# A change to a kernel

A Trainium2 kernel in raw Bass. Each change is traced through the code before it is run; then its result is given, and at the end why.

## The inputs

From the reference program:

~~~python
kernel_name = 'mk_seq_postln_d1_jaxref_r4_10acc4'
_drawn_inputs = setup_inputs
def setup_inputs(seed: int=0):
    np.random.seed(seed)
    _w = jnp.asarray
    def _L0_attn_setup():
        import jax, jax.numpy as jnp
        import numpy as np
        D_MODEL = 256
        D_STATE = 16
        D_CONV = 4
        EXPAND = 2
        D_INNER = EXPAND * D_MODEL
        DT_RANK = D_MODEL // 16
        BATCH = 4
        SEQ = 512
        key = jax.random.key(seed)
        ks = jax.random.split(key, 9)
        s = lambda k, shape, sc: jax.random.normal(k, shape, jnp.float32) * sc
        x = s(ks[0], (BATCH, SEQ, D_MODEL), 1.0)
        W_in = s(ks[1], (2 * D_INNER, D_MODEL), D_MODEL ** (-0.5))
        conv_w = s(ks[2], (D_INNER, D_CONV), D_CONV ** (-0.5))
        conv_b = s(ks[3], (D_INNER,), 0.02)
        W_xproj = s(ks[4], (DT_RANK + 2 * D_STATE, D_INNER), D_INNER ** (-0.5))
        W_dt = s(ks[5], (D_INNER, DT_RANK), DT_RANK ** (-0.5))
        b_dt = jax.random.uniform(ks[6], (D_INNER,), jnp.float32, -4.0, -1.0)
        A_log = jnp.log(jnp.tile(jnp.arange(1, D_STATE + 1, dtype=jnp.float32), (D_INNER, 1)))
        D_skip = jnp.ones((D_INNER,), jnp.float32)
        W_out = s(ks[7], (D_MODEL, D_INNER), D_INNER ** (-0.5))
        return dict(x=x, W_in=W_in, conv_w=conv_w, conv_b=conv_b, W_xproj=W_xproj, W_dt=W_dt, b_dt=b_dt, A_log=A_log, D_skip=D_skip, W_out=W_out)
    _L0_attn_in = _L0_attn_setup()
    def _L0_ffn_setup():
        import jax, jax.numpy as jnp
        import numpy as np
        DIM = 256
        HIDDEN = 768
        SCALE = 1.0 / 127.0
        def _dequant(w_int, dtype):
            return w_int.astype(dtype) * jnp.asarray(SCALE, dtype)
        key = jax.random.key(seed)
        k_x, k_g, k_u, k_d = jax.random.split(key, 4)
        x = jax.random.normal(k_x, (4, 512, DIM), dtype=jnp.float32)
        w_gate = jax.random.randint(k_g, (HIDDEN, DIM), -127, 128, dtype=jnp.int32)
        w_up = jax.random.randint(k_u, (HIDDEN, DIM), -127, 128, dtype=jnp.int32)
        w_down = jax.random.randint(k_d, (DIM, HIDDEN), -127, 128, dtype=jnp.int32)
        return {'x': x, 'w_gate': w_gate, 'w_up': w_up, 'w_down': w_down}
    _L0_ffn_in = _L0_ffn_setup()
    _d = {'L0_attn_x': _L0_attn_in['x'], 'L0_attn_W_in': _L0_attn_in['W_in'], 'L0_attn_conv_w': _L0_attn_in['conv_w'], 'L0_attn_conv_b': _L0_attn_in['conv_b'], 'L0_attn_W_xproj': _L0_attn_in['W_xproj'], 'L0_attn_W_dt': _L0_attn_in['W_dt'], 'L0_attn_b_dt': _L0_attn_in['b_dt'], 'L0_attn_A_log': _L0_attn_in['A_log'], 'L0_attn_D_skip': _L0_attn_in['D_skip'], 'L0_attn_W_out': _L0_attn_in['W_out'], 'L0_ffn_w_gate': _L0_ffn_in['w_gate'], 'L0_ffn_w_up': _L0_ffn_in['w_up'], 'L0_ffn_w_down': _L0_ffn_in['w_down']}
    _x0 = _d['L0_attn_x']
    _d['L0_attn_x'] = jax.random.normal(jax.random.fold_in(jax.random.key(seed), 1), (8, 1024, 256), dtype=_x0.dtype)
    del _x0
    return _d
def setup_inputs(seed=0):
    import zlib
    import numpy as np
    out = dict(_drawn_inputs(seed))
    spreads = {'L0_attn_D_skip': (1.0, 0.2)}
    factors = {'L0_attn_conv_b': 4.852}
    for name, (base, spread) in spreads.items():
        noise = np.random.default_rng([zlib.crc32(name.encode()), seed]).standard_normal(out[name].shape)
        drawn = base * np.exp(spread * noise) if base else spread * noise
        out[name] = jnp.asarray(drawn.astype(out[name].dtype))
    for name, factor in factors.items():
        out[name] = (out[name] * factor).astype(out[name].dtype)
    return out
~~~

## The kernel

This version passes the check below. Parts that the changes do not touch are left out, as marked.

~~~python
from contextlib import ExitStack
import concourse.bass as bass
from concourse import mybir
P = 128
T = 512
TB = T // P
TS = 32
HTS = 8
DECAYS = 3
HS = 3
DM = 256
DI = 512
CB = DI // P
N = 16
R = 16
KW = 4
# ... lines 17 to 29 left out
PE_SIDE = {
    (0, 1): [("sum", 14)], (0, 3): [("z", 0)], (1, 1): [("sum", 15), ("z", 1), ("turn", 3)],
    (1, 3): [("xi", 0)], (2, 1): [("z", 2), ("sum", 0)], (2, 3): [("out", 0)], (3, 1): [("xi", 1)],
    (3, 3): [("out", 1), ("z", 3), ("sum", 1), ("xi", 2)], (4, 2): [("sum", 2)], (5, 0): [("xi", 3)],
# ... lines 34 to 42 left out
ACT_SIDE = {
    (0, 0): [("hT", 60), ("hT", 61)], (0, 2): [("hT", 62), ("hT", 63)], (1, 0): [("hT", 0)],
    (1, 1): [("hT", 1), ("y", 3), ("z", 0)], (1, 2): [("z", 1)], (2, 0): [("hT", 2), ("hT", 3)],
    (2, 2): [("hT", 4), ("xi", 0), ("z", 2), ("hT", 5)], (2, 3): [("hT", 6)], (3, 0): [("hT", 7)],
    (3, 1): [("log", 1)], (3, 2): [("hT", 8), ("hT", 9)], (3, 3): [("xi", 1)], (4, 1): [("sz", 0), ("sz", 1)],
    (4, 2): [("z", 3)], (4, 3): [("hT", 10)], (5, 0): [("hT", 11), ("hT", 12)],
    (5, 1): [("hT", 13), ("hT", 14)],
    (5, 3): [("hT", 15), ("hT", 16), ("xi", 2), ("xi", 3), ("hT", 17), ("x1T", 0), ("hT", 18), ("x1T", 1)],
# ... lines 51 to 70 left out
POOL_SIDE = {
    (3, 0): [("gate", 3), ("diag", 1)], (3, 1): [("std", 1)], (4, 1): [("diag", 2)], (5, 0): [("diag", 3)],
    (5, 1): [("std", 0)], (6, 0): [("heads", 0)], (7, 1): [("dtu", 1)], (12, 1): [("gate", 0)],
    (15, 0): [("gate", 1)], (15, 1): [("gate", 2), ("dtu", 0), ("diag", 0)],
}
PE_FIRST = {
    (0, 3): [("xi", 0)], (1, 1): [("z", 0)], (1, 3): [("xi", 1)], (2, 2): [("z", 1)], (2, 3): [("xi", 2)],
    (3, 0): [("sum", 0)], (3, 1): [("sum", 1)], (3, 3): [("sum", 2)], (4, 2): [("z", 2)], (5, 0): [("z", 3)],
    (5, 2): [("sum", 3), ("xi", 3)], (7, 0): [("sum", 4)], (7, 1): [("sum", 5), ("xproj", 0)],
# ... lines 80 to 84 left out
ACT_FIRST = {
    (0, 0): [("log", 1)], (0, 2): [("xi", 0)], (1, 0): [("hT", 0)], (1, 1): [("hT", 1), ("z", 0)],
    (2, 0): [("hT", 2), ("hT", 3), ("xi", 1)], (2, 1): [("hT", 4)], (2, 2): [("hT", 5)],
    (2, 3): [("hT", 6), ("sz", 0), ("z", 1)], (3, 1): [("hT", 7), ("xi", 2)], (3, 2): [("hT", 8), ("hT", 9)],
# ... lines 89 to 91 left out
    (7, 1): [("xi", 3), ("u", 0), ("sz", 1), ("u", 1), ("hT", 23), ("hT", 24), ("u", 2), ("sz", 2), ("hT", 25), ("u", 3), ("sz", 3)],
# ... lines 93 to 108 left out
POOL_FIRST = {
    (3, 0): [("first_diag", 0), ("first_diag", 1)], (3, 1): [("first_diag", 2)], (5, 1): [("first_diag", 3)],
    (7, 0): [("dtu", 1)], (8, 0): [("heads", 0)], (11, 1): [("gate", 0)], (14, 0): [("gate", 1)],
# ... lines 112 to 177 left out
HEAD = ("xi", "xproj", "dt")
TAIL = ("out", "x1T", "gate", "up", "down")
class Chunk:
# ... lines 181 to 188 left out
    def index(self):
        return 2 * self.row + self.half
    def count(self, per, i):
        return self.row * (2 * per) + (self.half * per + i)
    def tokens(self):
        return self.row * (2 * T) + self.half * T
def wait(eng, sem, value):
    if not isinstance(value, int) or value > 0:
        eng.wait_ge(sem, value)
# ... lines 198 to 214 left out
    what, i = item
    if what in TAIL or item == ("turn", CB - 1):
        return kind != "first"
    return what not in HEAD or kind != "last"
# ... lines 219 to 225 left out
    before = [item for at in sorted(PE_FIRST) for item in PE_FIRST[at] if item[0] in HEAD]
# ... lines 227 to 233 left out
def mamba_ffn(nc, x, xT, W_inT, conv_w, conv_b, W_xT, W_dtT, b_dt, A_log, D_skip, W_outT,
# ... lines 235 to 239 left out
    with ExitStack() as ctx:
# ... lines 241 to 244 left out
        def sem(name):
            return ctx.enter_context(nc.semaphore(name))
# ... lines 247 to 253 left out
        cw = sb("cw", [P, CB, KW])
# ... lines 255 to 261 left out
        eps = sb("eps", [P, TB])
        minus = sb("minus", [P, TB])
# ... lines 264 to 266 left out
        xi = sb("xi", [P, CB, KW - 1 + T])
# ... lines 268 to 276 left out
        drive = sb("drive", [P, 4, 2, T])
        h = sb("h", [P, HS, T + LAPS, 4])
        hT = sb("hT", [P, HTS, T])
        yt = sb("yt", [P, T])
        yg = sb("yg", [P, CB, T])
        hid = sb("hid", [P, HB - CB, T])
        stats = sb("stats", [P, 2, TB, 6])
        mv = sb("mv", [P, 2, TB, 2])
        var = sb("var", [P, 2, TB])
        rstd = sb("rstd", [P, 2, TB])
        shift = sb("shift", [P, 2, TB])
        spare_g = sb("spare_g", [P, TB])
        spare_f = sb("spare_f", [P, 1])
        tp = [pb(f"tp{i}") for i in range(2)]
        yb = pb("yb")
        ring = [pb(f"ring{i}") for i in range(RING)]
        decay = [pb(f"decay{i}") for i in range(DECAYS)]
        def hidden_block(m):
            return xi[:, m, KW - 1:] if m < CB else hid[:, m - CB, :]
        def conv_steps(k, i):
            steps = k.count(CB * (KW - 1), i)
            return steps if steps <= (CB - 1) * (KW - 1) else steps - (KW - 1)
        def first_taps(tap):
            return h[:, HS - 1, tap * TS:(tap + 1) * TS, :].rearrange("p t s -> p (t s)")
        def bank(k, what, i):
            return ring[place[what, i, k.index] % RING]
        end_banks = [ring[len(order) % RING], ring[(len(order) + 1) % RING]] + decay
        end_order = [("out", 0), ("out", 1), ("turn", CB - 1), ("x1T", 0)]
        for s in range(2):
            if s == 1:
                end_order.append(("x1T", 1))
            for p in range(HB // 2):
                end_order += [("gate", p, s), ("up", p, s)]
        end_order += [("down", tb) for tb in range(TB)]
        end_place = {product: n for n, product in enumerate(end_order)}
        def end_bank(n):
            return end_banks[n % len(end_banks)]
        def of_half(k, s):
            return xt[:, (k.parity + 1) % 2, :, s * T // 2:(s + 1) * T // 2]
        def hidden_pair(p, s):
            tokens = slice(s * T // 2, (s + 1) * T // 2)
            if 2 * p < CB:
                return xi[:, 2 * p:2 * p + 2, slice(KW - 1 + tokens.start, KW - 1 + tokens.stop)]
            return hid[:, 2 * p - CB:2 * p - CB + 2, tokens]
        l_in = [sem("l_in0"), sem("l_in1")]; l_cv = sem("l_cv"); l_w = sem("l_w"); l_xt = [sem("l_xt0"), sem("l_xt1")]; l_res = sem("l_res")
        st_bc = sem("st_bc"); l_c = [sem(f"l_c{g}") for g in range(4)]; l_b = [sem(f"l_b{g}") for g in range(4)]
        st_out = sem("st_out")
        p_t = sem("p_t"); p_y = sem("p_y"); p_xi = sem("p_xi"); p_z = sem("p_z"); p_x = sem("p_x")
        p_dt = sem("p_dt"); p_turn = sem("p_turn"); p_out = sem("p_out"); p_x1T = sem("p_x1T")
        p_gate = sem("p_gate"); p_up = sem("p_up"); p_down = sem("p_down")
# ... lines 327 to 337 stand in the diff
        e_n = sem("e_n"); e_var = sem("e_var"); e_std = sem("e_std"); e_o = sem("e_o")
        f_mn = sem("f_mn"); f_e = sem("f_e"); f_ln = sem("f_ln"); f_dt = sem("f_dt"); f_dtu = sem("f_dtu"); f_diag = sem("f_diag"); f_conv = sem("f_conv"); f_b = sem("f_b"); f_dr = sem("f_dr")
        conv_loads = [
            (cw[:, :, :], conv_w.rearrange("(a p) n -> p a n", p=P)),
            (cbias[:, :], conv_b),
        ]
        loads = [
            (w_x[:, :, :], W_xT.rearrange("(a p) n -> p a n", p=P)),
            (w_dt[0:R, :], W_dtT),
            (bdt[:, :], b_dt),
            (a_neg[:, :, :], A_log.rearrange("(a p) n -> p a n", p=P)),
            (dsk[:, :], D_skip),
            (w_out[:, :, :], W_outT.rearrange("(a p) n -> p a n", p=P)),
            (w_g[:, :, :].bitcast(I32), w_gT.rearrange("(a p) n -> p a n", p=P)),
            (w_u[:, :, :].bitcast(I32), w_uT.rearrange("(a p) n -> p a n", p=P)),
            (w_d[:, :, :].bitcast(I32), w_dT.rearrange("(a p) n -> p a n", p=P)),
        ]
        ALL_LOADED = 16 * (1 + len(loads))
        SETUP_V = 4
        block = ctx.enter_context(nc.Block())
        @block.sync
        def _(eng):
            def load_xt(k):
                eng.dma_start(xt[:, k.parity, :, :],
                              xT[:, bass.ds(k.tokens(), T)].rearrange("(a p) t -> p a t", p=P))\
                   .then_inc(l_xt[k.parity], 16)
            def spread_bc(k, with_b=False):
                wait(eng, a_dbl, k.count(2, 2))
                eng.dma_start(bc_dram, dbl[R:R + 2 * N, :]).then_inc(st_bc, 16)
                wait(eng, st_bc, k.count(16, 16))
                for g in range(4):
                    if with_b:
                        if g == 0:
                            src = bc_dram[0:2, :].rearrange("(o n) t -> o n t", o=1)
                            eng.dma_start(b_all[:, 0:2, :], src.to_broadcast([P, 2, T])).then_inc(f_b, 16)
                            src = bc_dram[2:4, :].rearrange("(o n) t -> o n t", o=1)
                            eng.dma_start(b_all[:, 2:4, :], src.to_broadcast([P, 2, T])).then_inc(l_b[0], 16)
                        else:
                            load_b(g)
                    for s in range(4):
                        eng.dma_start(c_col[s:P - 3 + s:4, g, :], bc_dram[N + 4 * g + s, :].rearrange("(b t) -> t b", t=TS),
                                      allow_slow_non_contiguous=True).then_inc(l_c[g], 16)
            def load_b(g):
                src = bc_dram[4 * g:4 * g + 4, :].rearrange("(o n) t -> o n t", o=1)
                eng.dma_start(b_all[:, 4 * g:4 * g + 4, :], src.to_broadcast([P, 4, T]))\
                   .then_inc(l_b[g], 16)
            def store(k):
                wait(eng, a_o, k.count(4, 4))
                eng.dma_start(out[bass.ds(k.tokens(), T), :].rearrange("(a p) d -> p a d", p=P),
                              res[:, k.parity, :, :]).then_inc(st_out, 16)
# ... lines 388 to 392 left out
            def chunk(k, tail, head, more, late=True):
# ... lines 394 to 397 left out
                if head:
# ... lines 399 to 405 left out
                if head:
# ... lines 407 to 410 left out
            for part, done in ((slice(0, P), l_in[0]), (slice(P, DI), l_in[1]), (slice(DI, 2 * DI), l_w)):
                eng.dma_start(w_in[:, :, part], W_inT[:, part].rearrange("(a p) n -> p a n", p=P)).then_inc(done, 16)
                if part.start == 0:
# ... lines 414 to 416 left out
            for dst, src in loads:
                eng.dma_start(dst, src).then_inc(l_w, 16)
            load_xt(Chunk(0, 1))
            spread_bc(Chunk(0, 0), with_b=True)
            for half in range(2):
                chunk(Chunk(0, half), half == 1, True, True, False)
            for row in range(1, ROWS - 1):
                for half in range(2):
                    chunk(Chunk(row, half), True, True, True)
            for half in range(2):
                chunk(Chunk(ROWS - 1, half), True, half == 0, False)
            kl = Chunk(ROWS - 1, 1)
            load_res(kl)
            store(kl + -1)
            for done, blocks in ((2, slice(0, 2)), (3, slice(2, 3)), (4, slice(3, 4))):
                eng.wait_ge(e_o, done)
                eng.dma_start(out[kl.tokens() + blocks.start * P:kl.tokens() + blocks.stop * P, :]
                              .rearrange("(a p) d -> p a d", p=P), res[:, kl.parity, blocks, :]).then_inc(st_out, 16)
            eng.wait_ge(st_out, (2 * ROWS + 2) * 16)
        @block.gpsimd
        def _(eng):
            tt = nc.gpsimd.tensor_tensor
            def drive_unit(k, j, first=False):
                cb, n = j // 8, 2 * (j % 8)
                wait(eng, v_h, k.count(STEPS, 2 * (j - 4) + 2))
                if first and j == 0:
                    eng.wait_ge(f_b, 16)
                    eng.wait_ge(f_dtu, 1)
                    tt(drive[:, 0, 0, :], dtu[:, 0, :], b_all[:, 0, :], ALU.mult).then_inc(f_dr, 1)
                    tt(drive[:, 0, 1, :], dtu[:, 0, :], b_all[:, 1, :], ALU.mult).then_inc(g_dr, 1)
                    return
                if cb == 0 and (n == 2 if first and n < 4 else n % 4 == 0):
                    wait(eng, l_b[n // 4], k.count(16, 16))
                if first and j == 4:
                    eng.wait_ge(v_dt, 1)
                    tt(dtu[:, 1, :], dt[:, 1, :], u[:, 0, 1, :], ALU.mult).then_inc(f_dtu, 1)
                if first and j == 8:
                    eng.wait_ge(f_dtu, 2)
                elif j % 16 == 0:
                    wait(eng, g_dtu, k.count(2, j // 16 + 1))
                src = dtu[:, cb, :].rearrange("p (o t) -> p o t", o=1).to_broadcast([P, 2, T])
                tt(drive[:, j % 4, :, :], src, b_all[:, n:n + 2, :], ALU.mult).then_inc(g_dr, 1)
            def diagonals(k, g):
                wait(eng, l_c[g], k.count(64, 64))
                wait(eng, p_y, k.count(64, -64 + 4 * (12 + g) + 4))
                mask = of_token[:, :].rearrange("p (o t) -> p o t", o=1).to_broadcast([P, N, TS])
                col = c_col[:, g, :].rearrange("p (b o) -> p b o", o=1).to_broadcast([P, N, TS])
                tt(diag_c[:, g, :, :], mask, col, ALU.mult).then_inc(g_dc, 1)
            def gate_y(k, cb):
# ... lines 466 to 480 stand in the diff
                wait(eng, g_dr, k.count(32, -32 + 16 * (half + 1)))
                tt(dtu[:, two, :], dt[:, two, :], u[:, k.parity, two, :], ALU.mult).then_inc(g_dtu, 1)
            def scale_and_shift(k, norm):
                wait(eng, (v_s1, v_s2)[norm], k.count(8, 8))
                wait(eng, (v_x1, a_o)[norm], k.count(4, 0))
                tt(var[:, norm, :], mv[:, norm, :, 1], eps[:, :], ALU.add).then_inc(g_n[norm], 1)
                tt(shift[:, norm, :], mv[:, norm, :, 0], minus[:, :], ALU.mult).then_inc(g_n[norm], 1)
                eng.wait_ge(g_n[norm], k.count(4, 1))
                tt(rstd[:, norm, :], var[:, norm, :], half_neg[:, :], ALU.pow).then_inc(g_n[norm], 1)
                eng.wait_ge(g_n[norm], k.count(4, 3))
                tt(shift[:, norm, :], shift[:, norm, :], rstd[:, norm, :], ALU.mult).then_inc(g_n[norm], 1)
            def item(k, what, i, tail, head, late, first):
                if what == "end_std":
                    scale_and_shift(k + -1, 1)
                if what == "gate":
                    if i < CB - 1:
                        gate_y(k, i)
                    elif not first:
                        gate_y(k + -1, i)
                if what == "std" and (late if i else tail):
                    scale_and_shift(k + (-2 if i else -1), i)
                if what == "first_diag":
                    diagonals(k, i)
                if what == "diag" and i == 0 and head:
# ... lines 505 to 512 stand in the diff
                    if i == 1:
                        dt_times_u(k, 1)
            def side(k, q, j, tail, head, late, first):
                kind = kind_of(k.index, 2 * ROWS)
                for what, i in table_of(kind, POOL_SIDE, POOL_FIRST, POOL_LAST).get((q, j), []):
                    item(k, what, i, tail, head, late, first)
            def chunk(k, tail, head, late=True, first=False):
                side(k, 0, -1, tail, head, late, first)
                for q in range(QUADS):
                    for j in range(2):
                        drive_unit(k, 2 * q + j, first)
                        side(k, q, j, tail, head, late, first)
            nc.gpsimd.memset(w_dt[:, :], 0.0).then_inc(g_zero, 1)
            nc.gpsimd.memset(dbl[:, :], 0.0).then_inc(g_zero, 1)
            nc.gpsimd.memset(hT[:, 0, :], 0.0).then_inc(g_zero, 1)
            nc.gpsimd.memset(ident[:, :], 0.0).then_inc(g_set, 1)
            nc.gpsimd.memset(half_neg[:, :], -0.5).then_inc(g_set, 1)
            nc.gpsimd.memset(eps[:, :], EPS).then_inc(g_set, 1)
            nc.gpsimd.memset(minus[:, :], -1.0).then_inc(g_set, 1)
            nc.gpsimd.memset(of_token[:, :], 1.0).then_inc(g_set, 1)
            eng.wait_ge(g_set, 5)
            nc.gpsimd.affine_select(out=ident[:, :], in_=ident[:, :], compare_op=ALU.not_equal, fill=1.0,
                                    base=0, pattern=[[-1, P]], channel_multiplier=1).then_inc(g_set, 1)
            eng.wait_ge(g_set, 6)
            for base, sign in ((0, 1), (3, -1)):
                nc.gpsimd.affine_select(out=of_token[:, :], in_=of_token[:, :], compare_op=ALU.is_ge,
                                        fill=0.0, base=base, pattern=[[-4 * sign, TS]],
# ... lines 540 to 551 stand in the diff
            for row in range(1, ROWS - 1):
                for half in range(2):
                    chunk(Chunk(row, half), True, True)
            for half in range(2):
                chunk(Chunk(ROWS - 1, half), True, half == 0)
            kl = Chunk(ROWS - 1, 1)
            for what, i in POOL_END:
                item(kl, what, i, True, False, True, False)
            for step, (norm, first, last) in enumerate(((0, 0, 2), (0, 2, 4), (1, 0, 1), (1, 1, 2), (1, 2, 3), (1, 3, 4))):
                eng.wait_ge(e_var, step + 1)
                tt(rstd[:, norm, first:last], var[:, norm, first:last], half_neg[:, first:last], ALU.pow).then_inc(e_std, 1)
        @block.scalar
        def _(eng):
            act = nc.scalar.activation
            def decay_step(k, i, first=False):
                cb, n = i // N, i % N
                wait(eng, v_h, k.count(STEPS, decay_before(k.parity, i) + 1))
                if first and i == 0:
                    eng.wait_ge(f_dt, 1)
                elif i % 32 == 0 or first and i == N:
                    wait(eng, v_dt, k.count(2, i // 32 + 1))
                act(decay[decay_slot(k.parity, i)][:, :], dt[:, cb, :], ACT.Exp,
                    scale=a_neg[:, cb, n:n + 1]).then_inc(a_da, 1)
            def evacuate(k, g):
                wait(eng, p_t, k.count(64, g + 1))
                wait(eng, p_y, k.count(64, g - HTS + 1))
# ... lines 578 to 584 stand in the diff
                act(acc[:, cb, :], bank(k, "xi", cb)[:, :], ACT.Identity, scale=cw[:, cb, KW - 1:KW],
                    bias=cbias[:, cb:cb + 1]).then_inc(a_xi, 1)
                act(xi[:, cb, KW - 1:], bank(k, "xi", cb)[:, :], ACT.Copy).then_inc(a_xi, 1)
            def copy_z(k, cb):
                wait(eng, p_z, k.count(4, cb + 1))
                wait(eng, g_y, k.count(4, cb - 3))
                act(sz[:, cb, :], bank(k, "z", cb)[:, :], ACT.Copy).then_inc(a_z, 1)
            def copy_y(k, cb):
                wait(eng, p_y, k.count(64, 16 * (cb + 1)))
                wait(eng, p_turn, k.count(4, cb))
                act(yt[:, :], yb[:, :], ACT.Copy).then_inc(a_y, 1)
            def silu_u(k, cb):
                wait(eng, v_conv, conv_steps(k, 3 * (cb + 1)))
                wait(eng, v_y, k.count(4, -4))
                act(u[:, k.parity, cb, :], acc[:, cb, :], ACT.Silu).then_inc(a_u, 1)
            def silu_z(k, cb):
                eng.wait_ge(a_z, k.count(4, cb + 1))
                act(sz[:, cb, :], sz[:, cb, :], ACT.Silu).then_inc(a_sz, 1)
            def copy_dbl(k):
                wait(eng, p_x, k.count(1, 1))
                wait(eng, st_bc, k.count(16, 0))
                for b in range(2):
                    act(dbl[0:R + 2 * N, b * T // 2:(b + 1) * T // 2], bank(k, "xproj", 0)[b * P // 2:b * P // 2 + R + 2 * N, 0:T // 2],
                        ACT.Copy).then_inc(a_dbl, 1)
            def add_bias(k, cb):
                wait(eng, p_dt, k.count(4, cb + 1))
                act(acc[:, cb, :], bank(k, "dt", cb)[:, :], ACT.Identity, bias=bdt[:, cb:cb + 1]).then_inc(a_xb, 1)
            def softplus_log(k, half):
                two = dt[:, 2 * half:2 * half + 2, :]
                wait(eng, v_mn, k.count(2, half + 1))
                act(two, two, ACT.Exp).then_inc(a_e, 1)
                eng.wait_ge(a_e, k.count(2, half + 1))
                act(two, two, ACT.Ln, bias=1.0).then_inc(a_ln, 1)
            def copy_x1T(k, dh):
                wait(eng, p_x1T, k.count(2, dh + 1))
                act(xt[:, (k.parity + 1) % 2, dh, :], bank(k, "x1T", dh)[:, :], ACT.Copy).then_inc(a_x1T, 1)
            def normalise(k):
                wait(eng, g_n[1], k.count(4, 4))
                for tb in range(TB):
                    act(res[:, k.parity, tb, :], res[:, k.parity, tb, :], ACT.Identity, scale=rstd[:, 1, tb:tb + 1],
                        bias=shift[:, 1, tb:tb + 1]).then_inc(a_o, 1)
# ... lines 626 to 632 stand in the diff
                    end_item(k, what, *([] if i is None else [i]), *more)
                if what == "hT":
                    if i < 4 * QUADS - 4:
                        evacuate(k, i)
                    elif not first:
                        evacuate(k + -1, i)
                if what == "xi" and head:
                    copy_xi(k + 1, i)
                if what == "u" and head:
                    silu_u(k + 1, i)
                if what == "z":
                    copy_z(k, i)
                if what == "sz":
                    silu_z(k, i)
                if what == "xproj" and head:
                    copy_dbl(k + 1)
                if what == "bias" and head:
                    add_bias(k + 1, i)
                if what == "log" and i == 0 and head:
                    nc.scalar.preload_act_table_set(EXP_LN_SET)
                    softplus_log(k + 1, 0)
                if what == "log" and i == 1:
                    softplus_log(k, 1)
                if what == "y":
                    if i < CB - 1:
                        copy_y(k, i)
                    elif not first:
                        copy_y(k + -1, i)
                if what == "norm" and late:
                    normalise(k + -2)
                if what == "x1T" and tail:
                    copy_x1T(k + -1, i)
                if what == "tanh" and tail:
                    tanh_gate(k + -1, i, head)
            def side(k, q, j, tail, head, late, first):
                kind = kind_of(k.index, 2 * ROWS)
                for what, i, *more in table_of(kind, ACT_SIDE, ACT_FIRST, ACT_LAST).get((q, j), []):
                    item(k, what, i, tail, head, late, first, *more)
            def chunk(k, tail, head, late=True, first=False):
                side(k, 0, -1, tail, head, late, first)
                for q in range(QUADS):
                    for j in range(4):
                        i = 4 * q + 2 + j
                        if i < STEPS:
                            decay_step(k, i, first)
                        elif head:
                            decay_step(k + 1, i - STEPS)
                        side(k, q, j, tail, head, late, first)
            k0 = Chunk(0, 0)
            nc.scalar.preload_act_table_set(SILU_SET)
            eng.wait_ge(l_cv, 16 * len(conv_loads))
            for cb in range(CB - 1):
                copy_xi(k0, cb)
            eng.wait_ge(p_xi, CB)
            act(xi[:, CB - 1, KW - 1:], bank(k0, "xi", CB - 1)[:, :], ACT.Copy).then_inc(a_xi, 2)
            for cb in range(CB - 1):
                silu_u(k0, cb)
            eng.wait_ge(f_conv, 1)
            act(u[:, 0, CB - 1, :], decay[DECAYS - 1][:, :], ACT.Silu, bias=cbias[:, CB - 1:CB]).then_inc(a_u, 1)
            copy_dbl(k0)
# ... lines 693 to 695 left out
            add_bias(k0, 0)
            add_bias(k0, 1)
            for cb, (mn, e, ln) in enumerate(((f_mn, f_e, f_ln), (v_mn, a_e, a_ln))):
# ... lines 699 to 703 left out
            decay_step(k0, 0, True)
            add_bias(k0, 2)
            decay_step(k0, 1, True)
            add_bias(k0, 3)
# ... lines 708 to 722 left out
                act(hidden_pair(p, s), end_bank(end_place["gate", p, s])[:, :].rearrange("p (a t) -> p a t", a=2),
                    ACT.Tanh, scale=0.5).then_inc(e_th, 1)
            def end_item(k, what, *of):
                if what == "end_hT":
                    evacuate(k, *of)
                if what == "end_y":
                    copy_y(k, CB - 1)
                if what == "end_norm":
                    normalise(k + -1)
                if what == "end_x1T":
                    end_x1T(k, *of)
                if what == "end_tanh":
                    end_tanh(k, *of)
            kl = Chunk(ROWS - 1, 1)
            for what, *of in ACT_END:
                item(kl, what, of[0] if of else None, True, False, True, False, *of[1:])
        @block.vector
        def _(eng):
            tt, ts, stt = nc.vector.tensor_tensor, nc.vector.tensor_scalar, nc.vector.scalar_tensor_tensor
            def scan(k, i):
                q = i // 4
                wait(eng, a_da, k.count(STEPS, i + 1))
                if k.index == 0 and i == 0:
                    eng.wait_ge(f_dr, 1)
                elif i % 2 == 0 or k.index == 0 and i == 1:
                    wait(eng, g_dr, k.count(32, i // 2 + 1))
                if i % 4 == 0:
                    wait(eng, p_t, k.count(64, 4 * h_before(k.parity, q) + 4))
                start = 0.0
                if k.parity:
                    start = h[:, h_slot(0, q), h_offset(0, q) + T - 1, i % 4:i % 4 + 1]
                    if i % 4 == 0 and q < 2:
                        eng.wait_ge(v_h, (k + -1).count(STEPS, STEPS - 4 + 4 * q))
                at = h_offset(k.parity, q)
                nc.vector.tensor_tensor_scan(h[:, h_slot(k.parity, q), at:at + T, i % 4],
                                             decay[decay_slot(k.parity, i)][:, :],
                                             drive[:, (i // 2) % 4, i % 2, :], start, ALU.mult, ALU.add)\
                  .then_inc(v_h, 1)
            def add_skip(k, cb):
                wait(eng, p_turn, k.count(4, cb + 1))
                if cb == 0:
                    wait(eng, p_out, k.count(2, 0))
                    wait(eng, a_u, k.count(4, 4))
                stt(yg[:, cb, :], u[:, k.parity, cb, :], dsk[:, cb:cb + 1], bank(k, "turn", cb)[:, :], ALU.mult, ALU.add)\
                    .then_inc(v_y, 1)
            def conv(k, cb, part):
                if part == 0:
                    wait(eng, a_xi, k.count(8, 2 * cb + 2))
                for tap in ((2,), (1, 0))[part]:
                    if tap < 2:
# ... lines 773 to 778 stand in the diff
                wait(eng, a_da, k.count(STEPS, -STEPS + 32 * (half + 1)))
                ts(dt[:, two, :], acc[:, two, :], 40.0, None, ALU.min).then_inc(v_mn, 1)
            def softplus_max(k, half):
                two = slice(2 * half, 2 * half + 2)
                wait(eng, a_ln, k.count(2, half + 1))
                tt(dt[:, two, :], acc[:, two, :], dt[:, two, :], ALU.max).then_inc(v_dt, 1)
            def add_and_stats(k, i, norm, ready, what, done, stat):
                wait(eng, ready, k.count(2, i + 1))
                if norm == 0 and i == 0:
                    wait(eng, l_res, k.count(16, 16))
                two = res[:, k.parity, 2 * i:2 * i + 2, :]
                tt(two, bank(k, what, i)[:, :].rearrange("p (a d) -> p a d", a=2), two, ALU.add).then_inc(done, 1)
                eng.wait_ge(done, k.count(2, i + 1))
                for tb in (2 * i, 2 * i + 1):
                    nc.vector.bn_stats(stats[:, norm, tb, :], res[:, k.parity, tb, :]).then_inc(stat, 1)
                eng.wait_ge(stat, k.count(8, 4 * i + 2))
                nc.vector.memset(spare[:, :], 0.0)
                for tb in (2 * i, 2 * i + 1):
                    nc.vector.bn_aggr(mv[:, norm, tb, :], stats[:, norm, tb, :]).then_inc(stat, 1)
            def normalise(k):
                wait(eng, g_n[0], k.count(4, 4))
                for tb in range(TB):
                    ts(res[:, k.parity, tb, :], res[:, k.parity, tb, :], rstd[:, 0, tb:tb + 1], shift[:, 0, tb:tb + 1],
                       ALU.mult, ALU.add).then_inc(v_x1, 1)
            def gate_silu(k, m):
                wait(eng, a_th, k.count(6, m + 1))
                stt(hidden_block(m), hidden_block(m), 1.0, bank(k, "gate", m)[:, :], ALU.add, ALU.mult).then_inc(v_gs, 1)
            def hidden(k, m):
                wait(eng, p_up, k.count(6, m + 1))
                eng.wait_ge(v_gs, k.count(6, m + 1))
                tt(hidden_block(m), bank(k, "up", m)[:, :], hidden_block(m), ALU.mult).then_inc(v_hid, 1)
            def rest_of_layer(k, what, i):
                if what == "r1":
                    add_and_stats(k, i, 0, p_out, "out", v_r1, v_s1)
                if what == "norm":
                    normalise(k)
                if what == "gs":
                    gate_silu(k, i)
                if what == "hid":
                    hidden(k, i)
                if what == "r2":
                    add_and_stats(k, i, 1, p_down, "down", v_r2, v_s2)
            def item(k, what, of, tail, head, first):
                if what.startswith("end_"):
                    end_item(k, what, *of)
                i, *part = of or [None]
                if what == "clamp":
                    if i == 1:
                        clamp(k, 1)
                    elif head:
                        clamp(k + 1, 0)
                if what == "max":
                    if i == 1:
                        softplus_max(k, 1)
                    elif head:
# ... lines 834 to 839 stand in the diff
                    elif not first:
                        add_skip(k + -1, i)
                if tail:
                    rest_of_layer(k + -1, what, i)
            def side(k, q, j, tail, head, first):
                kind = kind_of(k.index, 2 * ROWS)
                for what, *of in table_of(kind, DVE_SIDE, DVE_FIRST, DVE_LAST).get((q, j), []):
                    item(k, what, of, tail, head, first)
            def chunk(k, tail, head, first=False):
                side(k, 0, -1, tail, head, first)
                for q in range(QUADS):
                    for j in range(4):
# ... lines 852 to 861 stand in the diff
            ts(w_d[:, :, :], w_d[:, :, :].bitcast(I32), 1.0 / 127.0, 0.5, ALU.mult, ALU.mult)\
                .then_inc(v_set, 1)
            eng.wait_ge(a_set, 1)
            ts(a_neg[:, :, :], a_neg[:, :, :], -1.0, None, ALU.mult).then_inc(v_set, 1)
            for cb, done in enumerate((f_mn, v_mn)):
                eng.wait_ge(a_xb, cb + 1)
                ts(dt[:, cb, :], acc[:, cb, :], 40.0, None, ALU.min).then_inc(done, 1)
            for cb, (ln, done) in enumerate(((f_ln, f_dt), (a_ln, v_dt))):
                eng.wait_ge(ln, 1)
                tt(dt[:, cb, :], acc[:, cb, :], dt[:, cb, :], ALU.max).then_inc(done, 1)
                if cb == 0:
                    eng.wait_ge(done, 1)
                    tt(dtu[:, cb, :], dt[:, cb, :], u[:, 0, cb, :], ALU.mult).then_inc(f_dtu, 1)
            for half in range(2):
                chunk(Chunk(0, half), half == 1, True, half == 0)
            for row in range(1, ROWS - 1):
                for half in range(2):
                    chunk(Chunk(row, half), True, True)
            for half in range(2):
                chunk(Chunk(ROWS - 1, half), True, half == 0)
            def end_skip(k):
                cb = CB - 1
                eng.wait_ge(p_turn, k.count(4, cb + 1))
                stt(yg[:, cb, :], u[:, k.parity, cb, :], dsk[:, cb:cb + 1], end_bank(2)[:, :], ALU.mult, ALU.add)\
                    .then_inc(v_y, 1)
            def end_gate_y(k):
                cb = CB - 1
                eng.wait_ge(a_sz, k.count(4, cb + 1))
                eng.wait_ge(v_y, k.count(4, cb + 1))
                tt(yg[:, cb, :], yg[:, cb, :], sz[:, cb, :], ALU.mult).then_inc(e_gy, 1)
            def end_norm(k, norm, blocks, done):
                first, last = blocks[0], blocks[-1] + 1
                for tb in blocks:
                    nc.vector.bn_stats(stats[:, norm, tb, :], res[:, k.parity, tb, :]).then_inc(e_stat, 1)
                count = TB * norm + last
                wait(eng, (v_x1, a_o)[norm], k.count(4, 0))
                eng.wait_ge(e_stat, count)
                for tb in blocks:
                    nc.vector.bn_aggr(mv[:, norm, tb, :], stats[:, norm, tb, :]).then_inc(e_sum, 1)
                eng.wait_ge(e_sum, count)
                step = 3 + first if norm else 1 + first // 2
                ts(var[:, norm, first:last], mv[:, norm, first:last, 1], EPS, None, ALU.add).then_inc(e_var, 1)
                eng.wait_ge(e_std, step)
                stt(shift[:, norm, first:last], mv[:, norm, first:last, 0], -1.0, rstd[:, norm, first:last],
                    ALU.mult, ALU.mult).then_inc(e_n, 1)
                eng.wait_ge(e_n, step)
                for tb in blocks:
                    op = ts(res[:, k.parity, tb, :], res[:, k.parity, tb, :], rstd[:, norm, tb:tb + 1],
                            shift[:, norm, tb:tb + 1], ALU.mult, ALU.add)
                op.then_inc(done, 1)
            def end_r1(k, s):
# ... lines 913 to 916 left out
                tt(two, end_bank(s)[:, :].rearrange("p (a d) -> p a d", a=2), two, ALU.add).then_inc(v_r1, 1)
                eng.wait_ge(v_r1, k.count(2, s + 1))
                end_norm(k, 0, (2 * s, 2 * s + 1), e_x1)
            def end_gate_silu(k, p, s):
                eng.wait_ge(e_th, 3 * s + p + 1)
                bank_of_gate = end_bank(end_place["gate", p, s])[:, :].rearrange("p (a t) -> p a t", a=2)
                stt(hidden_pair(p, s), hidden_pair(p, s), 1.0, bank_of_gate, ALU.add, ALU.mult).then_inc(e_gs, 1)
            def end_hidden(k, p, s):
# ... lines 925 to 927 left out
                tt(hidden_pair(p, s), bank_of_up, hidden_pair(p, s), ALU.mult).then_inc(e_hid, 1)
            def end_r2(k, tb):
                eng.wait_ge(e_down, tb + 1)
                block = res[:, k.parity, tb, :]
                tt(block, end_bank(end_place["down", tb])[:, 0:DM], block, ALU.add).then_inc(v_r2, 1)
# ... lines 933 to 951 left out
        def _(eng):
            mm = nc.tensor.matmul
            def transposes(k, g):
                q, f = g // 4, g % 4
                if f == 0:
                    wait(eng, v_h, k.count(STEPS, 4 * q + 4))
# ... lines 958 to 964 left out
            def sum_states(k, g):
# ... lines 966 to 971 left out
                for b in range(4):
                    last = mm(yb[b * TS:(b + 1) * TS, f * P:(f + 1) * P], diag_c[:, q % 4, 4 * f + b, :],
                              hT[:, (64 * k.index + g) % HTS, b * P:(b + 1) * P], start=g % 16 == 0, stop=q % 4 == 3,
# ... lines 975 to 980 left out
            def left(k, what, n):
                evacuated = {
                    "xi": (a_xi, k.count(8, 2 * n + 2)),
# ... lines 984 to 986 left out
                    "turn": (v_y, k.count(4, n + 1)),
# ... lines 988 to 998 left out
            def in_xi(k, cb):
                if cb == 0:
                    wait(eng, l_xt[k.parity], k.row * 16 + (k.half // 2 + 1) * 16)
                product(bank(k, "xi", cb)[:, :], [(w_in[:, d, cb * P:(cb + 1) * P], xt[:, k.parity, d, :])
# ... lines 1003 to 1037 left out
            def turn_x1(k, dh):
                wait(eng, v_x1, k.count(4, 4))
# ... lines 1040 to 1059 left out
            def dense(k, what, i):
                if what == "xi":
# ... lines 1062 to 1080 left out
            def item(k, kind, what, *of):
# ... lines 1082 to 1089 left out
                elif in_chunk((what, *of), kind):
                    c = owner(what, *of, k.index)
                    room(place[what, *of, c])
                    dense(k + (c - k.index), what, *of)
# ... lines 1094 to 1137 left out
            def end_gate_up(k, what, p, s):
# ... lines 1139 to 1142 left out
                if before[0] == "turn":
                    eng.wait_ge(v_y, k.count(4, 4))
# ... lines 1145 to 1187 left out
            for at, (what, i, c) in enumerate(order):
                if c > 0 or what not in HEAD:
                    break
                if (what, i) == ("xi", 1):
                    eng.wait_ge(l_in[1], 16)
                if what == "xproj":
                    eng.wait_ge(f_diag, KW)
                    eng.wait_ge(a_xi, 2 * CB)
                    for tap in range(KW):
                        last = mm(decay[DECAYS - 1][:, :], first_taps(tap), xi[:, CB - 1, tap:tap + T],
                                  start=tap == 0, stop=tap == KW - 1)
                    last.then_inc(f_conv, 1)
# ... lines 1200 to 1237 left out
~~~

## The check

Each version is built for the chip and then run in the instruction-level simulator with its race detector on. The run must end, and the outputs must be finite and agree with the reference within bounds. A version can fail by a data race, a semaphore race, a deadlock, NaN or inf, wrong values, a read of memory that it has not written, or a refusal by the build. The simulator fills memory that was never written with NaN and refuses most reads of bytes that still belong to an earlier tile.

## Change 1, to the kernel above

~~~diff
--- before.py
+++ after.py
@@ -327,11 +327,11 @@
         a_da = sem("a_da"); a_ev = sem("a_ev"); a_xi = sem("a_xi"); a_u = sem("a_u"); a_z = sem("a_z")
         a_sz = sem("a_sz"); a_xb = sem("a_xb"); a_dbl = sem("a_dbl"); a_e = sem("a_e"); a_ln = sem("a_ln")
         a_y = sem("a_y"); a_x1T = sem("a_x1T"); a_th = sem("a_th"); a_o = sem("a_o"); a_set = sem("a_set")
-        v_h = sem("v_h"); v_x1 = sem("v_x1"); v_y = sem("v_y"); v_conv = sem("v_conv"); v_mn = sem("v_mn"); v_dt = sem("v_dt")
+        v_h = sem("v_h"); v_head = sem("v_head"); v_x1 = sem("v_x1"); v_y = sem("v_y"); v_conv = sem("v_conv"); v_mn = sem("v_mn"); v_dt = sem("v_dt")
         v_r1 = sem("v_r1"); v_s1 = sem("v_s1"); v_gs = sem("v_gs")
         v_hid = sem("v_hid"); v_r2 = sem("v_r2"); v_s2 = sem("v_s2"); v_set = sem("v_set")
         g_set = sem("g_set"); g_zero = sem("g_zero"); g_dr = sem("g_dr"); g_dc = sem("g_dc"); g_y = sem("g_y")
-        g_head = sem("g_head"); g_dtu = sem("g_dtu")
+        g_dtu = sem("g_dtu")
         g_n = [sem("g_n1"), sem("g_n2")]
         e_gy = sem("e_gy"); e_x1 = sem("e_x1"); e_gate = sem("e_gate"); e_up = sem("e_up"); e_th = sem("e_th")
         e_gs = sem("e_gs"); e_hid = sem("e_hid"); e_down = sem("e_down"); e_sum = sem("e_sum"); e_stat = sem("e_stat")
@@ -466,15 +466,6 @@
                 wait(eng, v_y, k.count(4, cb + 1))
                 wait(eng, a_sz, k.count(4, cb + 1))
                 tt(yg[:, cb, :], yg[:, cb, :], sz[:, cb, :], ALU.mult).then_inc(g_y, 1)
-            def heads(k):
-                wait(eng, v_conv, conv_steps(k, 0))
-                if k.index == 1:
-                    eng.wait_ge(f_conv, 1)
-                tt(spare_g[:, :], eps[:, :], minus[:, :], ALU.mult)
-                if k.parity:
-                    nc.gpsimd.tensor_copy(xi[:, :, 0:KW - 1], xi[:, :, T:T + KW - 1]).then_inc(g_head, 1)
-                else:
-                    nc.gpsimd.memset(xi[:, :, 0:KW - 1], 0.0).then_inc(g_head, 1)
             def dt_times_u(k, half):
                 two = slice(2 * half, 2 * half + 2)
                 wait(eng, v_dt, k.count(2, half + 1))
@@ -505,8 +496,6 @@
                     diagonals(k + 1, 0)
                 if what == "diag" and i > 0 and not first:
                     diagonals(k, i)
-                if what == "heads" and head:
-                    heads(k + 2)
                 if what == "dtu":
                     if i == 0 and head:
                         dt_times_u(k + 1, 0)
@@ -540,12 +529,10 @@
                                         channel_multiplier=sign).then_inc(g_set, 1)
                 eng.wait_ge(g_set, 7 if sign > 0 else 8)
             k0 = Chunk(0, 0)
-            heads(k0)
             eng.wait_ge(l_cv, 16 * len(conv_loads))
             for tap in range(KW):
                 tt(first_taps(tap), ident[:, :], cw[:, CB - 1, tap:tap + 1].to_broadcast([P, P]), ALU.mult)\
                     .then_inc(f_diag, 1)
-            heads(k0 + 1)
             nc.gpsimd.memset(spare_f[:, :], 0.0).then_inc(g_dtu, 1)
             for half in range(2):
                 chunk(Chunk(0, half), half == 1, True, False, half == 0)
@@ -578,7 +565,7 @@
                 act(hT[:, (64 * k.index + g) % HTS, :], tp[g % 2][:, :], ACT.Copy).then_inc(a_ev, 1)
             def copy_xi(k, cb):
                 wait(eng, p_xi, k.count(4, cb + 1))
-                wait(eng, g_head, k.count(1, 1))
+                wait(eng, v_head, k.count(1, 1))
                 wait(eng, v_dt, k.count(2, -1 + cb // 2))
                 if cb == 0:
                     wait(eng, p_down, k.count(2, -4))
@@ -626,7 +613,7 @@
             def tanh_gate(k, m, more):
                 wait(eng, p_gate, k.count(6, m + 1))
                 if m == 0 and more:
-                    wait(eng, g_head, (k + 3).count(1, 1))
+                    wait(eng, v_head, (k + 3).count(1, 1))
                 act(hidden_block(m), bank(k, "gate", m)[:, :], ACT.Tanh, scale=0.5).then_inc(a_th, 1)
             def item(k, what, i, tail, head, late, first, *more):
                 if what.startswith("end_"):
@@ -773,6 +760,14 @@
                         eng.wait_ge(v_conv, conv_steps(k, 3 * cb + 2 - tap))
                     stt(acc[:, cb, :], xi[:, cb, tap:tap + T], cw[:, cb, tap:tap + 1], acc[:, cb, :],
                         ALU.mult, ALU.add).then_inc(v_conv, 1)
+            def heads(k):
+                wait(eng, v_conv, conv_steps(k, 0))
+                if k.index == 1:
+                    eng.wait_ge(f_conv, 1)
+                if k.parity:
+                    nc.vector.tensor_copy(xi[:, :, 0:KW - 1], xi[:, :, T:T + KW - 1]).then_inc(v_head, 1)
+                else:
+                    nc.vector.memset(xi[:, :, 0:KW - 1], 0.0).then_inc(v_head, 1)
             def clamp(k, half):
                 two = slice(2 * half, 2 * half + 2)
                 wait(eng, a_xb, k.count(4, 2 * half + 2))
@@ -834,6 +829,8 @@
                         softplus_max(k + 1, 0)
                 if what == "conv" and head:
                     conv(k + 1, i, part[0])
+                    if (i, *part) == (CB - 1, 1):
+                        heads(k + 2)
                 if what == "skip":
                     if i < CB - 1:
                         add_skip(k, i)
@@ -852,10 +849,12 @@
                         scan(k, 4 * q + j)
                         side(k, q, j, tail, head, first)
             k0 = Chunk(0, 0)
+            heads(k0)
             eng.wait_ge(l_cv, 16 * len(conv_loads))
             for cb in range(CB - 1):
                 conv(k0, cb, 0)
                 conv(k0, cb, 1)
+            heads(k0 + 1)
             eng.wait_ge(l_w, ALL_LOADED)
             for w, s in ((w_g, 1.0 / 127.0), (w_u, 1.0 / 127.0)):
                 ts(w[:, :, :], w[:, :, :].bitcast(I32), s, None, ALU.mult).then_inc(v_set, 1)
~~~

### Trace

1. The hunks, in order.
   - Semaphores: `v_head` added, `g_head` removed.
   - GpSimd: `heads(k)` is removed, with its waits on `v_conv` and `f_conv` and its `spare_g` write. The `"heads"` item and the two setup calls also go.
   - ScalarE: `copy_xi` and `tanh_gate` wait on `v_head` with the old counts.
   - VectorE: `heads(k)` is defined with the same two waits. It writes `xi[:, :, 0:3]` and reads `xi[:, :, 512:515]` for odd chunks.
   - VectorE items: `heads(k + 2)` follows `conv(k + 1, 3, 1)`.
   - VectorE setup: `heads(k0)` comes first, and `heads(k0 + 1)` follows the nine setup taps.

2. Names. The printed code uses `g_head` only on changed lines. `("heads", 0)` stays in the Pool tables, but `item` on GpSimd matches no branch for it, so it does nothing. The semaphore total is unchanged. `spare_g` stays allocated and unused.

3. Count of `v_head`. `k.count(1, 1)` is index + 1. `heads(k0)` gives 1 and `heads(k0 + 1)` gives 2. Chunk 0 runs `heads(k + 2)`, which gives 3, and chunk 1 gives 4. A middle chunk c takes the value to c + 3, which is what `copy_xi` of chunk c + 2 waits for. The last chunk with `head` true is `Chunk(ROWS - 1, 0)`. It issues a surplus memset for index 2·ROWS, as the old call guarded by `head` did. Only VectorE increments the semaphore, and nothing clears it.

4. Is `heads` called exactly once per chunk? The trigger is `(i, *part) == (CB - 1, 1)`. `of` unpacks to `i = 3, part = [1]`, so the tuple is `(3, 1)` and matches. The DVE tables are left out. The call sits under the same `head` condition as the conv.

5. Could `heads(k + 2)` wait for a conv that stands after it on its own queue? It waits for `conv_steps(k + 2, 0)`. For k = 0 that is count 24, less 3, so 21. Setup supplies 9 and chunk 1 supplies 12, which makes 21. This hangs only if some conv of k + 1 follows (3, 1). Inside conv, `eng.wait_ge(v_conv, conv_steps(k, 3 * cb + 2 - tap))` asks for 10 steps of the chunk before tap 1 of block 3. For tap 0 it asks for 11, and tap 0 is then the twelfth. So all twelve steps have been issued once (3, 1) has run, and the order is forced.

6. Setup on VectorE. `heads(k0)`: `conv_steps` is 0, so there is no wait. The memset runs and `v_head` becomes 1. ScalarE's `copy_xi(k0, 0)` waits for `v_head` 1 and `p_xi` 1, and its `v_dt` target is at most 0. Then `conv(k0, 0, 0)` waits for `a_xi` 2. No cycle forms.
   `heads(k0 + 1)`: `conv_steps` is 12 − 3 = 9, exactly the nine taps issued above it. Then it waits for `f_conv` 1.

7. Does `f_conv` need anything that VectorE issues later? It is a new block in front of `v_set` and the clamps. PE raises it after `f_diag` 4 and `a_xi` 8. `f_diag` comes from GpSimd after `g_set` and `l_cv`, and GpSimd no longer waits for `v_conv` there. `a_xi` 8 comes from three `copy_xi` calls and one `act` with increment 2, all ahead of any `silu_u`. PE's earlier products are the `xi` blocks, which need `w_in` and `xt`. PE's opening lines are left out, so a setup wait there cannot be read. Nothing printed in this chain needs `v_set`, `f_mn` or `v_dt`.

8. Reads of the head columns. `conv(k0, cb, 0)` reads `xi[:, cb, 2:514]`, whose column 2 comes from the VectorE memset. The Trainium skill's VectorE page says that queue order does not make a same-engine read-after-write safe. Here conv waits for `a_xi` 2cb + 2, and those acts run only after ScalarE saw `v_head` 1, raised on completion of the memset. The edge passes through ScalarE. PE's four-tap product waits for `a_xi` 8, and ScalarE's waits precede that as well. Later chunks have the same chain, since `copy_xi(k + 1)` waits for `v_head` at that chunk's value.

9. Overwriting the head. The old readers of columns 0 to 2 are the conv taps and, for chunk 0, PE's product. The `v_conv` wait demands that every tap has completed, not merely been issued. `f_conv` covers the PE read for index 1.

10. Source of the copy. Columns 512:515 are written by ScalarE's `act(xi[:, cb, KW - 1:]...)`. For index 1, blocks 0 to 2 are covered by the conv waits on `a_xi` 2, 4 and 6. Block 3 is covered because `f_conv` follows PE's `a_xi` 8. For index 3, `conv(k, 3, 0)` has waited for that chunk's `a_xi` 8. Source 512:515 and destination 0:3 are disjoint, so the overlap hazard of two-port mode does not arise. All operands lie in SBUF on one partition start, which is legal for VectorE.

11. Overwriting the source. `hidden_block(m)` for m < 4 is `xi[:, m, 3:]`, which includes columns 512:515. Could tanh land before the copy has read them? In chunk k, `tanh_gate(k − 1, 0)` waits for `(k + 2).count(1, 1)`, exactly the new `heads(k + 2)`. Blocks 1 to 3 follow on ScalarE's queue. `gate_silu` waits for `a_th`, so VectorE's own writes also come after. In the last chunk `more` is false, but the surplus `heads` is a memset of 0:3 and reads no tail.

12. Could tanh and VectorE now block each other, with `gs` placed before conv (3, 1)? That cycle would exist with the old code too, since the old `heads` needed the same `v_conv`. The new call adds no external wait after index 1, so it does not create the cycle.

13. Waits lost on GpSimd. Did later Pool work rest on `v_conv` or `f_conv`? `drive_unit` has `v_h`, `l_b`/`f_b` and `f_dtu`/`g_dtu`. `dt_times_u` has `v_dt`, which follows `a_xb` and so the silu of u. `diagonals` has `l_c` and `p_y`, and `scale_and_shift` has its own waits. The h slot holding `first_taps` is overwritten only by VectorE's scans, and VectorE now waits for `f_conv` itself. No access is left bare.

14. Neighbours. After `heads`, VectorE goes to scans, weight casts or side items, none of which touches `xi` heads without `a_xi`.

15. Weighing. The riskiest new access is the VectorE copy from `xi[:, :, 512:515]`, which tanh later overwrites. It is closed by `wait(eng, v_head, (k + 3).count(1, 1))` in `tanh_gate`, and its input by the `a_xi` and `f_conv` waits. What remains is an unseen PE setup wait or an unseen use of `g_head`. The forecast is that the version passes.

Verdict before the run: it passes the check (chance of passing: 90 in 100).

### Result

The version passed the check. It also gave the right result on a Trainium2 chip.

## Why change 1 passed

A near version failed with a data race:

~~~text
RaceCondition: Single-core race (core 0)
WRITE(xi) without proper synchronization with prior op READ(xi) which is DVE instruction #10, but this WRITE is only synchronized with DVE instructions through #9.
Prior Instruction I-9331 : DVE TensorScalarPtr wait:S[v_conv]>=8 out=[dt.float32@acc_set+1024:[[2048, 128], [1, 512]]] in=[dt.float32@xi_set+1030:[[2060, 128], [1, 512]], dt.float32@cw_set+8:[[16, 128], [1, 1]], dt.float32@acc_set+1024:[[2048, 128], [1, 512]]] op0=AluOpType.mult reverse0=False op1=AluOpType.add reverse1=False apply_transpose=False is_tensor_scalar_addr=False is_scalar_tensor_tensor=True is_tensor_tensor_scan=False negate_second_output=False  update:S[v_conv]++1
[cut]
~~~

From that version to this one:

~~~diff
--- before.py
+++ after.py
@@ -762,4 +762,5 @@
                         ALU.mult, ALU.add).then_inc(v_conv, 1)
             def heads(k):
+                wait(eng, v_conv, conv_steps(k, 0))
                 if k.index == 1:
                     eng.wait_ge(f_conv, 1)
~~~

The weak place is the head copy in setup. VectorE now overwrites `xi[:, :, 0:KW - 1]` right behind its own conv taps, which read those columns. The new `heads` keeps `wait(eng, v_conv, conv_steps(k, 0))`. For `k0 + 1` the target is 12 − 3 = 9, the count of completed setup taps, and `f_conv` covers PE's read of block 3.

The near version lacks only that wait. Its message names the ninth tap. The offset `xi_set+1030` is 2 × 515, so block 2, tap 0, with `wait:S[v_conv]>=8`. With `heads(k0)` first, the nine taps are DVE instructions #2 to #10. The write is not printed, but is likely the `tensor_copy` of `heads(k0 + 1)`. The wait for 8 inside #10 orders it through #9 only; #10 itself stays open, and `f_conv` says nothing of VectorE's taps.

The rule comes from the message: an earlier place on the same VectorE queue is not completion, so a write after a read needs a wait that covers the read, or an explicit drain. The VectorE skill page measures stale same-engine reads after writes. The near version on a chip was not run.

The same count holds later, 21 for `heads` of chunk 2. Readers of the fresh columns wait on `a_xi`, raised after `v_head`.

The trace in hindsight. The forecast was right. Step 9 decided it: the `v_conv` wait demands "that every tap has completed, not merely been issued", which is exactly what the near version lacks, and step 6 had the right target of 9. Step 4 rested on the left-out DVE tables, step 7 on PE's left-out opening lines, and steps 12 and 13 on placements in tables not fully printed. The result settles for the checker the doubts step 15 kept open: no unseen use of `g_head` breaks the build, and no unseen PE setup wait closes a cycle. Step 15 ranked the copy's source above its destination, though the near run failed on a write, likely to the destination.

To carry over. When an overwrite moves onto the engine whose own instructions read those bytes, check that it still waits for the last reader's semaphore count, since this race detector does not take VectorE queue order as completion.
